# A change to a kernel

A Trainium2 kernel in raw Bass. Each change is traced through the code before it is run; then its result is given, and at the end why.

## The inputs

From the reference program:

~~~python
kernel_name = 'mk_xattn_ffn_d2_seqx_r8_7a8386'
~~~

The reference program's inputs, by name, type and shape:

~~~text
x: float32 [8, 128, 128]
ctx_768: float32 [8, 128, 96]
L0_xattn_Wq: float32 [128, 512]
L0_xattn_Wk: float32 [96, 512]
L0_xattn_Wv: float32 [96, 512]
L0_xattn_Wo: float32 [512, 128]
L0_xattn_bo: float32 [128]
L0_ffn_Wg: float32 [128, 8]
L0_ffn_W1: float32 [8, 128, 256]
L0_ffn_W2: float32 [8, 128, 256]
L0_ffn_W3: float32 [8, 256, 128]
L1_xattn_Wq: float32 [128, 128]
L1_xattn_bq: float32 [128]
L1_xattn_Wk: float32 [96, 128]
L1_xattn_bk: float32 [128]
L1_xattn_Wv: float32 [96, 128]
L1_xattn_bv: float32 [128]
L1_xattn_Wo: float32 [128, 128]
L1_xattn_bo: float32 [128]
L1_ffn_k0: bool [256, 512]
L1_ffn_k1: bool [512, 512]
L1_ffn_k2: bool [512, 128]
L1_ffn_s0: float32 []
L1_ffn_s1: float32 []
L1_ffn_s2: float32 []
~~~

## The kernel

This version passes the check below. Parts that the changes do not touch are left out, as marked.

~~~python
from contextlib import ExitStack
import concourse.bass as bass
from concourse import mybir
F32 = mybir.dt.float32
F32R = mybir.dt.float32r
I32 = mybir.dt.int32
U32 = mybir.dt.uint32
U8 = mybir.dt.uint8
ALU = mybir.AluOpType
ACT = mybir.ActivationFunctionType
X = mybir.AxisListType.X
P = 128
NB = 8
NP = NB // 2
TG = 512
NT = NB * P // TG
C = 128
CK = 96
# ... lines 19 to 22 left out
E = 8
HID = 256
NH = HID // P
# ... lines 26 to 31 left out
def f32(ap):
    return ap.bitcast(F32)
def program(nc, a, out):
    with ExitStack() as ctx:
        def sb(name, shape, dt=F32):
            return ctx.enter_context(nc.sbuf_tensor(name, shape, dt))
        def sem(name):
            return ctx.enter_context(nc.semaphore(name))
        x_sb = sb("x_sb", [P, NB, C])
        ctx_sb = sb("ctx_sb", [P, NB, CK])
# ... lines 42 to 48 stand in the diff
        stats = sb("stats", [P, NB, 6])
        meanvar = sb("meanvar", [P, NB, 2])
        ve = sb("ve", [P, NB])
# ... lines 52 to 56 left out
        xT_hi = sb("xT_hi", [P, NB * P], F32R)
        xT_lo = sb("xT_lo", [P, NB * P], F32R)
        w_raw = sb("w_raw", [P, 2, I0])
        wq0, wk0, w12 = w_raw[:, 0, :], w_raw[0:CK, 1, :], w_raw
# ... lines 61 to 78 left out
        wg = sb("wg", [C, E])
        lg = sb("lg", [P, NB, E])
# ... lines 81 to 93 left out
        w3 = sb("w3", [P, 2, NH, C])
# ... lines 95 to 111 left out
        part = sb("part", [P, 2, TG], F32R)
# ... lines 113 to 124 left out
        d0_w = sb("d0_w", [P, F1], F32R)
        d1_w = sb("d1_w", [P, F1 // P, F2], F32R)
        d2_w = sb("d2_w", [P, F2 // P, C], F32R)
        scale = sb("scale", [P, 3])
        scale2 = sb("scale2", [P, 3])
        h_c = sb("h_c", [P, 2, F1 // P, TG], F32R)
        uT = kT0[:, 0:2, :].rearrange("p t (c n) -> p t c n", c=NH)
        silu = kT0[:, 2, :].rearrange("p (c n) -> p c n", c=NH)
        relu = kT0[:, 0:2, :].rearrange("p t (c n) -> p (t c) n", c=2)
# ... lines 134 to 142 left out
        D_ORDER = ([(0, 0, m) for m in range(4)] + [(1, 0, 0), (1, 0, 1), (0, 1, 0), (0, 1, 1), (1, 0, 2), (0, 1, 2),
                    (0, 1, 3), (1, 0, 3)] + [(1, 1, m) for m in range(4)] + [(2, 0, 0), (2, 1, 0)])
        h_at = {(0, 0): h_a, (0, 1): h_b, (1, 0): h_c, (1, 1): h_a}
        yT = oT[:, :, :]
        fin = o_sb[:, :, :]
# ... lines 148 to 156 stand in the diff
        pool_step = sem("pool_step")
        ctxT_ps, ctxT_f, ctxT_h, ctxT_ok = (sem(n) for n in ("ctxT_ps", "ctxT_f", "ctxT_h", "ctxT_ok"))
        k0_ps, k0_ok, v0_ps, v0_ok = (sem(n) for n in ("k0_ps", "k0_ok", "v0_ps", "v0_ok"))
        ln_st, ln_mv, ln_nw, ln_rs, ln_xn, ln_ps, ln_hi, ln_lo, ln_f = (sem(n) for n in (
            "ln_st", "ln_mv", "ln_nw", "ln_rs", "ln_xn", "ln_ps", "ln_hi", "ln_lo", "ln_f"))
        xb0, xb1 = sem("xb0"), sem("xb1")
        a_q_ps, a_qe, a_qo, a_s, a_max, a_exp, a_pt_ps, a_pt_v, a_pt_a, a_o, a_rs, a_norm, a_oT_ps, a_oT, a_wo, a_x = (
            sem("a_" + n) for n in ("q_ps", "qe", "qo", "s", "max", "exp", "pt_ps", "pt_v", "pt_a", "o", "rs", "norm",
                                    "oT_ps", "oT", "wo", "x"))
        g_ps, g_lg, g_top, g_idx, g_f, g_d, g_e, g_s, g_w, g_pick, g_sel, g_ok = (
            sem("g_" + n) for n in ("ps", "lg", "top", "idx", "f", "d", "e", "s", "w", "pick", "sel", "ok"))
        b_hi, b_lo, b_h, b_g, b_silu, b_u, b_y, b_acc = (
            sem("b_" + n) for n in ("hi", "lo", "h", "g", "silu", "u", "y", "acc"))
        k1_ps, k1_part, k1_st, v1_ps, v1_ok = (sem(n) for n in ("k1_ps", "k1_part", "k1_st", "v1_ps", "v1_ok"))
        c_q_ps, c_part, c_q, c_k, c_qs, c_v, c_s, c_max, c_sub, c_exp, c_pt_ps, c_pt, c_o, c_ov, c_ovT, c_rs, c_norm, \
# ... lines 172 to 179 stand in the diff
        def repeated(ap):
            return ap[:, :].rearrange("c (h d) -> c h d", d=D1).unsqueeze(2).to_broadcast([ap.shape[0], H1, NS, D1])
        def row(ap, n):
            return ap.rearrange("(o c) -> o c", o=1).to_broadcast([n, ap.shape[0]])
        def diagonal(j, half, column):
            flat = v_bd[j].rearrange("p h c -> p (h c)")
            first = half * 8 * P + column
            return bass.AP(tensor=flat.tensor, offset=flat.offset + first, ap=[flat.ap[0], [P + 8, 8], [1, 8]])
        block = ctx.enter_context(nc.Block())
        @block.sync
        def _(sp):
            sp.dma_start(ctx_sb[:, :, :], A["ctx_768"].rearrange("b t c -> t b c")).then_inc(ld_ctx, 16)
            sp.dma_start(wv0[:, :], A["L0_xattn_Wv"]).then_inc(ld_v0, 16)
            sp.dma_start(x_sb[:, :, :], A["x"].rearrange("b t c -> t b c")).then_inc(ld_x, 16)
            for dst, src in ((wk0, A["L0_xattn_Wk"]), (wq0, A["L0_xattn_Wq"]),
                             (wo0[:, :, :], A["L0_xattn_Wo"].rearrange("(k p) c -> p k c", p=P)),
                             (bo0[:, :], row(A["L0_xattn_bo"], P)), (wg[:, :], A["L0_ffn_Wg"])):
                sp.dma_start(dst, src).then_inc(ld_w0, 16)
            for dst, src in ((wq1[:, :], A["L1_xattn_Wq"]), (wk1[0:CK, :], A["L1_xattn_Wk"]),
                             (wk1[CK:CK1, :], row(A["L1_xattn_bk"], 1)), (wv1[0:CK, :], A["L1_xattn_Wv"]),
                             (wv1[CK:CK1, :], row(A["L1_xattn_bv"], 1)), (bq1[:, :], row(A["L1_xattn_bq"], 2)),
                             (wo1[:, :], A["L1_xattn_Wo"]), (bo1[:, :], row(A["L1_xattn_bo"], P))):
                sp.dma_start(dst, src).then_inc(ld_w1, 16)
            for dst, src in ((k0_i[:, :, :], A["L1_ffn_k0"].rearrange("(k p) c -> p k c", p=P)),
                             (k1_i[:, :, :], A["L1_ffn_k1"].rearrange("(k p) c -> p k c", p=P)),
                             (k2_i[:, :, :], A["L1_ffn_k2"].rearrange("(k p) c -> p k c", p=P)),
# ... lines 206 to 222 stand in the diff
                             fin[:, t, :].rearrange("p (b c) -> p b c", c=C)).then_inc(stored, 16)
            sp.wait_ge(stored, 16 * NT)
        @block.gpsimd
        def _(pool):
# ... lines 227 to 233 left out
            chain(pool.memset(zero[:, :], 0.0))
# ... lines 235 to 240 left out
            chain(pool.iota(iota_e[:, :, :], [[0, NB], [1, E]], base=0, channel_multiplier=0,
# ... lines 242 to 244 left out
            for w, hi, lo in ((wk0, wk0_hi, wk0_lo), (wq0, wq0_hi, wq0_lo)):
                rows = w.shape[0]
                chain(pool.tensor_copy(hi[0:rows, :], w))
                pool.tensor_tensor(lo[0:rows, :], w, f32(hi[0:rows, :]), ALU.subtract).then_inc(split_w0, 1)
# ... lines 249 to 253 left out
            def split_repeated(w, hi, lo):
                chain(pool.tensor_copy(stacked(hi), repeated(w)))
                pool.tensor_tensor(stacked(lo), repeated(w), stacked(f32(hi)), ALU.subtract).then_inc(split_w1, 1)
            pool.wait_ge(k0_ps, NC0 * NT)
            split_repeated(wk1, wk1_hi, wk1_lo)
            pool.memset(f32(ones_r[:, :]), 1.0).then_inc(split_w1, 1)
            chain(pool.memset(block_of[:, :], 1.0))
            chain(pool.affine_select(out=block_of[:, :], in_=block_of[:, :], compare_op=ALU.is_ge, fill=0.0, base=0,
                                     pattern=[[-32, 4]], channel_multiplier=1))
# ... lines 263 to 271 stand in the diff
                pool.tensor_tensor(w12_lo[:, buf, :], w12[:, buf, :], f32(w12_hi[:, buf, :]), ALU.subtract).then_inc(b_lo, 1)
            split_expert(0, 0)
            split_expert(1, 1)
            pool.wait_ge(ld_d, 16 * 6)
            pool.tensor_scalar(d1_w[:, :, :], k1_u[:, :, :], 2.0, -1.0, ALU.mult, ALU.add).then_inc(d_w, 1)
            pool.tensor_scalar(d2_w[:, :, :], k2_u[:, :, :], 2.0, -1.0, ALU.mult, ALU.add).then_inc(d_w, 1)
            pool.wait_ge(a_q_ps, 2 * NP)
# ... lines 279 to 286 left out
            with pool.Fori(1, E // 2) as i:
                for buf in range(2):
                    split_expert(i * 2 + buf, buf)
            def stage_k(b, j):
                keys = f32(k_st[:, :, bass.ds(b * P, P)]).unsqueeze(2).to_broadcast([P, NG, 4, P])
                blocks = block_of[:, :].unsqueeze(1).unsqueeze(3).to_broadcast([P, NG, 4, P])
                pool.tensor_tensor(k_bd[:, j, :, :, :], keys, blocks, ALU.mult).then_inc(c_k, 1)
            def stage_q(b, j):
                pool.tensor_copy(q_st[:, j, :, :], f32(q_all[:, :, bass.ds(b * P, P)])).then_inc(c_qs, 1)
            def stage_v(b, j):
                for half in range(2):
                    src = v1[:, bass.ds(b, 1), 64 * half:64 * half + 64].rearrange("p o (h d) -> p (o h) d", d=D1)
# ... lines 299 to 305 stand in the diff
            for b in range(NB):
                pool.wait_ge(ln_xn, 2 * NB + b + 1)
# ... lines 308 to 313 stand in the diff
                pool.wait_ge(c_o, p * 8 - 4)
                stage_v(p * 2, 0)
                pool.wait_ge(c_s, p * 8)
# ... lines 317 to 321 left out
        def _(pe):
# ... lines 323 to 326 left out
            def ln_transposes(s, t):
                for k in range(4):
                    pe.wait_ge(ln_xn, NB * s + 4 * t + k + 1)
                    ins = pe.transpose(ps[:, LN_BANK[s][t], k * P:(k + 1) * P], xn[:, 4 * t + k, :], ident[:, :])
                ins.then_inc(ln_ps, 1)
# ... lines 332 to 347 left out
            for n in range(NC0 * NT):
# ... lines 349 to 352 left out
                sl = slice(t * TG, (t + 1) * TG)
                split3(ps[:, 2 + n % 2, :], wk0_hi[0:CK, k * P:(k + 1) * P], wk0_lo[0:CK, k * P:(k + 1) * P],
                       ctxT_hi[0:CK, sl], ctxT_lo[0:CK, sl]).then_inc(k0_ps, 1)
# ... lines 356 to 418 left out
            pe.wait_ge(ln_lo, NT)
            pe.wait_ge(ln_hi, NT)
            a_queries(0)
            pe.wait_ge(k0_ok, NC0 * NT)
# ... lines 423 to 429 left out
            with pe.Fori(1, NP - 1) as p:
                a_step(p, False, False)
            a_step(NP - 1, False, True)
# ... lines 433 to 437 left out
            def k1_keys(i, m):
                for k in range(2):
                    gs, cols = slice((2 * m + k) * P, (2 * m + k + 1) * P), bass.ds(i * 2 * P, 2 * P)
                    ins = split3(ps[:, M0 + m, k * 2 * P:(k + 1) * 2 * P], wk1_hi[:, gs], wk1_lo[:, gs],
                                 ctxT_hi[:, cols], ctxT_lo[:, cols])
                ins.then_inc(k1_ps, 1)
            def b_hidden(q, buf, t):
                for c in range(NH):
                    v = q * NH + c
                    if not (isinstance(q, int) and q == 0):
                        pe.wait_ge(b_u, v - 1)
                    sl = slice(t * TG, (t + 1) * TG)
                    for half, bank, s in ((0, c, b_h), (HID, 2 + c, b_g)):
# ... lines 451 to 457 stand in the diff
                        ins = pe.matmul(ps[:, 4 + slot, k * C:(k + 1) * C], uT[:, slot, c, k * P:(k + 1) * P],
                                        w3[:, buf, c, :], start=(c == 0), stop=(c == NH - 1))
                ins.then_inc(b_y, 1)
            pe.wait_ge(ln_lo, 2 + 1)
            pe.wait_ge(b_lo, 1)
            pe.wait_ge(v1_ok, NT)
            b_hidden(0, 0, 0)
            ln_transposes(1, 1)
            pe.wait_ge(ln_f, NT)
            for b in range(NB):
                ins = pe.matmul(ps[:, 5, b * E:(b + 1) * E], xT[:, b * P:(b + 1) * P], wg[:, :], start=True, stop=True)
            ins.then_inc(g_ps, 1)
            pe.wait_ge(ln_lo, 2 * NT)
            pe.wait_ge(split_w1, 3)
# ... lines 472 to 500 stand in the diff
                pe.wait_ge(ln_lo, 2 * NT + t + 1)
                pe.wait_ge(ln_hi, 2 * NT + t + 1)
                if n > NG:
                    pe.wait_ge(c_q, n)
                gs, sl = slice(g * P, (g + 1) * P), slice(t * TG, (t + 1) * TG)
                split3(ps[:, bank, :], wq1_hi[:, gs], wq1_lo[:, gs], xT_hi[:, sl], xT_lo[:, sl], stop=False)
# ... lines 507 to 529 left out
            def c_values(p, u, first):
                j, half = u // 4, u % 4 // 2
                pe.wait_ge(c_pt, p * 8 + (u + 1))
                if u % 4 == 0:
                    pe.wait_ge(c_v, p * 4 + (2 * j + 2))
                    if not (first and isinstance(p, int)):
                        pe.wait_ge(c_x, p * 2 + (j - 1))
                    elif j == 1:
                        pe.wait_ge(c_q, NG * NT)
                for h in range(4):
                    hh = 4 * (u % 4) + h
                    ins = pe.matmul(ps[:, M0 + j, half * P:(half + 1) * P], v_bd[j][:, hh, :],
                                    sh1T[:, u % 4, h * P:(h + 1) * P], start=(hh % 8 == 0), stop=(hh % 8 == 7))
                ins.then_inc(c_o, 1)
            def c_tail(b, j, stage):
                if stage == 0:
                    pe.wait_ge(c_ov, b + 1)
                    for half in range(2):
                        ins = pe.transpose(ps[:, M0 + j, (2 + half) * P:(3 + half) * P], ov[:, half * P:(half + 1) * P],
                                           ident[:, :])
                    ins.then_inc(c_ovT, 1)
                elif stage == 1:
                    pe.wait_ge(c_norm, b + 1)
                    pe.transpose(ps[:, M0 + j, 0:P], o1[:, :], ident[:, :]).then_inc(c_oT_ps, 1)
# ... lines 554 to 559 stand in the diff
                        c_queries(NG + u)
                    if not (last and u + 3 >= 8):
                        c_scores(p, u + 3)
                    if not (last and u == 7):
                        c_turn(p, u + 1)
                    c_values(p, u, first)
                    if u < 3 and not first:
# ... lines 567 to 577 stand in the diff
            with pe.Fori(1, NP - 1) as p:
# ... lines 579 to 614 stand in the diff
                act.activation(xT_hi[:, sl], ps[:, LN_BANK[s][t], :], ACT.Copy).then_inc(ln_hi, 1)
                if s == 1:
                    act.activation(xT[:, sl], ps[:, LN_BANK[s][t], :], ACT.Copy).then_inc(ln_f, 1)
            for t in range(NT):
                act.wait_ge(ctxT_ps, t + 1)
                act.activation(ctxT[0:CK, t * TG:(t + 1) * TG], ps[0:CK, t, :], ACT.Copy).then_inc(ctxT_f, 1)
            act.wait_ge(const_ok, 3)
            act.wait_ge(ctxT_f, NT)
            for t in range(NT):
                sl = slice(t * TG, (t + 1) * TG)
                act.activation(ctxT_hi[:, sl], ctxT[:, sl], ACT.Copy).then_inc(ctxT_h, 1)
            for b in range(NB):
                act.wait_ge(v0_ps, b + 1)
                act.activation(v0[:, b, :], ps[:, 4 + b % 2, :], ACT.Copy).then_inc(v0_ok, 1)
                if b >= NB - NT:
                    ln_hi_copy(0, b - (NB - NT))
            def a_query_copy(n):
                act.wait_ge(zeros_ok, 1)
                for m in range(2):
                    act.wait_ge(a_q_ps, n + m + 1)
                    act.activation(q_od[64:P, 2 * m:2 * m + 2, :],
                                   ps[64:P, M0 + m, :].rearrange("p (k t) -> p k t", k=2), ACT.Copy,
                                   scale=D0 ** -0.5).then_inc(a_qo, 1)
            def a_exp_heads(p, j):
                act.wait_ge(a_max, p * 2 + j + 1)
                for h in range(H0):
                    ins = act.activation(probs[:, j, h, :], ps[:, 2 * j + h // 4, (h % 4) * P:(h % 4 + 1) * P], ACT.Exp,
                                         bias=negmax[:, j, h:h + 1], scale=1.0, accum_out=sums[:, j, h:h + 1])
                ins.then_inc(a_exp, 1)
            def a_oT_copy(p, j):
                act.wait_ge(a_oT_ps, p * 2 + j + 1)
                act.activation(oT[:, j, :], ps[:, M0 + j, :], ACT.Copy).then_inc(a_oT, 1)
            def a_step(p, last):
                a_exp_heads(p, 1)
                if not last:
                    a_query_copy(p * 2 + 2)
                act.wait_ge(a_pt_ps, p * 2 + 2)
                act.activation(probsT[:, 1, 4:8, :].rearrange("p h k -> p (h k)"), ps[:, 5, :], ACT.Copy).then_inc(a_pt_a, 1)
                a_oT_copy(p, 0)
                a_oT_copy(p, 1)
                if last:
                    ln_hi_copy(1, 0)
                else:
                    a_exp_heads(p + 1, 0)
            a_query_copy(0)
            a_exp_heads(0, 0)
# ... lines 661 to 666 stand in the diff
                               ACT.Copy).then_inc(v1_ok, 1)
            def b_silu_step(q):
                for c in range(NH):
                    v = q * NH + c
                    act.wait_ge(b_h, v + 1)
                    if not (isinstance(q, int) and q == 0):
                        act.wait_ge(b_u, v - 1)
                    act.activation(silu[:, c, :], ps[:, c, :], ACT.Silu).then_inc(b_silu, 1)
            def k1_signed(i, m):
                act.wait_ge(k1_ps, i * 2 + (m + 1))
# ... lines 677 to 698 stand in the diff
                    act.wait_ge(c_q, n - 1)
# ... lines 700 to 705 stand in the diff
            def c_exp_unit(p, u):
                act.wait_ge(c_sub, p * 8 + (u + 1))
                act.activation(sh1[:, u % 4, :], sh1[:, u % 4, :], ACT.Exp, scale=D1 ** -0.5).then_inc(c_exp, 1)
            def c_turn_copy(p, u):
                act.wait_ge(c_pt_ps, p * 8 + (u + 1))
                act.activation(sh1T[:, u % 4, :], ps[:, 4 + u % 2, :], ACT.Copy).then_inc(c_pt, 1)
            def c_tail(b, j, stage):
                if stage == 0:
                    act.wait_ge(c_o, b * 4 + 4)
                    act.activation(ov[:, :], ps[:, M0 + j, 0:2 * P], ACT.Copy).then_inc(c_ov, 1)
                elif stage == 2:
                    act.wait_ge(c_oT_ps, b + 1)
                    act.activation(o1T[:, :], ps[:, M0 + j, 0:P], ACT.Copy).then_inc(c_oT, 1)
            def c_step(p, first, last):
                for u in range(8):
# ... lines 721 to 724 left out
                    if first and u < 4:
                        c_query_signed(NG + u)
                    if not (last and u + 2 >= 8):
# ... lines 728 to 733 stand in the diff
            c_step(0, True, False)
            with act.Fori(1, NP - 1) as p:
# ... lines 736 to 757 stand in the diff
            def ln_stats(b):
                dve.bn_stats(stats[:, b:b + 1, :].rearrange("p o s -> p (o s)") if isinstance(b, int) else
                             stats[:, bass.ds(b, 1), :].rearrange("p o s -> p (o s)"),
                             x_sb[:, b, :] if isinstance(b, int) else
                             x_sb[:, bass.ds(b, 1), :].rearrange("p o c -> p (o c)")).then_inc(ln_st, 1)
# ... lines 763 to 766 left out
            def ln_root(s, t):
                bs = slice(4 * t, 4 * t + 4)
# ... lines 769 to 774 left out
                newton(dve.tensor_scalar(rs[:, bs].bitcast(I32), nt[:, bs].bitcast(I32), -1.0, float(RSQRT_SEED), ALU.mult, ALU.add))
                newton(dve.tensor_tensor(nt[:, bs], rs[:, bs], rs[:, bs], ALU.mult))
                newton(dve.tensor_tensor(nu[:, bs], nt[:, bs], ve[:, bs], ALU.mult))
                newton(dve.scalar_tensor_tensor(nt[:, bs], nu[:, bs], -10.0 / 3, nu[:, bs], ALU.add, ALU.mult))
                newton(dve.scalar_tensor_tensor(rs[:, bs], nt[:, bs], 5.0, rs[:, bs], ALU.add, ALU.mult))
                newton(dve.tensor_tensor(nt[:, bs], rs[:, bs], rs[:, bs], ALU.mult))
                newton(dve.scalar_tensor_tensor(nu[:, bs], nt[:, bs], -0.5 * 0.375 ** 3, ve[:, bs], ALU.mult, ALU.mult))
                newton(dve.scalar_tensor_tensor(rs[:, bs], nu[:, bs], 1.5 * 0.375, rs[:, bs], ALU.add, ALU.mult))
            def ln_scale(t):
                for b in range(4 * t, 4 * t + 4):
                    dve.tensor_scalar(xn[:, b, :], x_sb[:, b, :], meanvar[:, b, 0:1], rs[:, b:b + 1],
                                      ALU.subtract, ALU.mult).then_inc(ln_xn, 1)
            def ln_low(s, t):
                dve.wait_ge(ln_hi, NT * s + t + 1)
                if s == 1:
                    dve.wait_ge(ln_f, t + 1)
                sl = slice(t * TG, (t + 1) * TG)
                dve.tensor_tensor(xT_lo[:, sl], ps[:, LN_BANK[s][t], :], f32(xT_hi[:, sl]), ALU.subtract).then_inc(ln_lo, 1)
# ... lines 793 to 797 left out
            for t in range(NT):
                dve.wait_ge(ctxT_h, t + 1)
                sl = slice(t * TG, (t + 1) * TG)
                dve.tensor_tensor(ctxT_lo[:, sl], ctxT[:, sl], f32(ctxT_hi[:, sl]), ALU.subtract).then_inc(ctxT_ok, 1)
# ... lines 802 to 804 left out
            dve.tensor_tensor(d0_w[:, :], k0_u[:, 0, :], k0_u[:, 1, :], ALU.subtract).then_inc(d_w, 1)
            dve.tensor_scalar(scale2[:, :], scale[:, :], 2.0, None, ALU.mult).then_inc(masks, 1)
            dve.wait_ge(masks, 1)
            dve.tensor_scalar(scale2[:, 0:1], scale2[:, 0:1], 2.0, None, ALU.mult).then_inc(masks, 1)
            dve.wait_ge(const_ok, 4)
            dve.tensor_scalar(bit_i[:, 0:1], row_i[:, :], 4, 1, ALU.logical_shift_right, ALU.bitwise_and).then_inc(masks, 1)
            dve.tensor_scalar(bit_i[:, 1:2], row_i[:, :], 3, 1, ALU.logical_shift_right, ALU.bitwise_and).then_inc(masks, 1)
            dve.tensor_scalar(bit_i[:, 2:3], row_i[:, :], 0, 1, ALU.logical_shift_right, ALU.bitwise_and).then_inc(masks, 1)
            dve.wait_ge(masks, 5)
            dve.tensor_copy(is_lo[:, :], bit_i[:, :]).then_inc(masks, 1)
            dve.wait_ge(masks, 6)
            dve.tensor_scalar(sign[:, :], is_lo[:, :], -2.0, 1.0, ALU.mult, ALU.add).then_inc(masks, 1)
            dve.wait_ge(masks, 7)
            dve.wait_ge(ld_w1, 16 * 8)
            dve.tensor_scalar(bq1_r[:, :], bq1[:, :], sign[0:2, 2:3], None, ALU.mult).then_inc(masks, 1)
            dve.wait_ge(masks, 8)
            dve.scalar_tensor_tensor(bq1_p[:, :], bq1[:, :], is_lo[0:2, 2:3], f32(bq1_r[:, :]), ALU.mult, ALU.add).then_inc(masks, 1)
            dve.wait_ge(masks, 9)
            dve.tensor_copy(stacked(bq1_s), repeated(bq1_p)).then_inc(masks, 1)
            for t in range(NT):
                ln_low(0, t)
            for n in range(NC0 * NT):
                k, t = n // NT, n % NT
                dve.wait_ge(k0_ps, n + 1)
                dve.tensor_copy(kT0[:, k, t * TG:(t + 1) * TG], ps[:, 2 + n % 2, :]).then_inc(k0_ok, 1)
            def a_query_copy(n):
                for m in range(2):
                    dve.wait_ge(a_q_ps, n + m + 1)
                    dve.tensor_scalar(q_ev[0:64, 2 * m:2 * m + 2, :],
                                      ps[0:64, M0 + m, :].rearrange("p (k t) -> p k t", k=2), D0 ** -0.5, None,
                                      ALU.mult).then_inc(a_qe, 1)
# ... lines 836 to 844 left out
            def a_normalise(p, j):
# ... lines 846 to 849 left out
                dve.tensor_tensor(o_sb[:, j, :].rearrange("p (h d) -> p h d", d=D0),
                                  ps[:, 2 * j, :].rearrange("p (h d) -> p h d", d=D0),
                                  rsum[:, j, :].unsqueeze(2).to_broadcast([P, H0, D0]), ALU.mult).then_inc(a_norm, 1)
            def a_residual(p, j):
                dve.wait_ge(a_wo, p * 2 + j + 1)
                xs = x_sb[:, bass.ds(p * 2 + j, 1), :].rearrange("p o c -> p (o c)")
                dve.tensor_tensor(xs, ps[:, M0 + j, 0:C], xs, ALU.add).then_inc(a_x, 1)
# ... lines 857 to 891 left out
            def b_gate(q, slot):
                for c in range(NH):
                    v = q * NH + c
                    dve.wait_ge(b_silu, v + 1)
                    dve.wait_ge(b_g, v + 1)
                    dve.tensor_tensor(uT[:, slot, c, :], ps[:, 2 + c, :], silu[:, c, :], ALU.mult).then_inc(b_u, 1)
            def b_add(q, slot, e, t, before):
                dve.wait_ge(b_y, q + 1)
                dve.wait_ge(b_acc, before)
                for k in range(4):
                    b = 4 * t + k
                    ins = dve.scalar_tensor_tensor(x_sb[:, b, :], ps[:, 4 + slot, k * C:(k + 1) * C],
                                                   comb[:, bass.ds(e, 1), b:b + 1].rearrange("p o b -> p (o b)"),
                                                   x_sb[:, b, :], ALU.mult, ALU.add)
                ins.then_inc(b_acc, 1)
            def k1_stack(i, m):
                dve.wait_ge(k1_part, i * 2 + (m + 1))
                dve.scalar_tensor_tensor(k_st[:, 2 * m:2 * m + 2, bass.ds(i * 2 * P, 2 * P)],
                                         ps[:, M0 + m, :].rearrange("p (g n) -> p g n", g=2), is_lo[:, 1:2],
                                         f32(part[:, m, :]).rearrange("p (g n) -> p g n", g=2),
                                         ALU.mult, ALU.add).then_inc(k1_st, 1)
            b_gate(0, 0)
            dve.wait_ge(g_ps, 1)
            dve.tensor_copy(lg[:, :, :].rearrange("p b e -> p (b e)"), ps[:, 5, 0:NB * E]).then_inc(g_lg, 1)
# ... lines 916 to 919 left out
                dve.wait_ge(g_top, b + 1)
                dve.max_index(topi[:, b, :], top[:, b, :], lg[:, b, :]).then_inc(g_idx, 1)
            dve.wait_ge(g_top, NB)
# ... lines 923 to 928 stand in the diff
            dve.wait_ge(g_w, 2)
            for k in range(2):
                dve.tensor_tensor(pick[:, k, :, :], iota_e[:, :, :], topf[:, :, k:k + 1].to_broadcast([P, NB, E]),
                                  ALU.is_equal).then_inc(g_pick, 1)
            for k in range(2):
                dve.wait_ge(g_pick, k + 1)
                dve.tensor_tensor(picked[:, k, :, :], pick[:, k, :, :], gw[:, k, :].unsqueeze(2).to_broadcast([P, NB, E]),
                                  ALU.mult).then_inc(g_sel, 1)
            dve.wait_ge(g_sel, 2)
            for t in range(NT):
                bs = slice(4 * t, 4 * t + 4)
                dve.tensor_tensor(comb[:, :, bs].rearrange("p e b -> p b e"), picked[:, 0, bs, :], picked[:, 1, bs, :],
# ... lines 941 to 947 stand in the diff
                b_add(q + 1, 1, e, 1, q + 2)
                b_gate(q + 3, 1)
                k1_stack(i, 1)
# ... lines 951 to 960 stand in the diff
            b_add(q + 2, 0, E - 1, 0, q + 3)
# ... lines 962 to 972 stand in the diff
            def c_query_stack(n):
                g, t = n % NG, n // NG
                dve.wait_ge(c_part, n + 1)
                dve.scalar_tensor_tensor(q_all[:, g, t * TG:(t + 1) * TG], ps[:, g if t == 0 else M0 + 1, :],
                                         is_lo[:, 0:1], f32(part[:, n % 2, :]), ALU.mult, ALU.add).then_inc(c_q, 1)
            ln_root(2, 1)
# ... lines 979 to 985 stand in the diff
                src = ps[:, u % 4, :].rearrange("p (h k) -> p h k", k=P)
                dve.tensor_reduce(negmax1[:, u % 4, :], src, X, ALU.max, negate=True).then_inc(c_max, 1)
                if not (isinstance(p, int) and n < 4):
                    dve.wait_ge(c_pt_ps, n - 3)
                dve.wait_ge(c_max, n + 1)
                dve.tensor_tensor(sh1[:, u % 4, :].rearrange("p (h k) -> p h k", k=P), src,
                                  negmax1[:, u % 4, :].unsqueeze(2).to_broadcast([P, 4, P]), ALU.add).then_inc(c_sub, 1)
            def c_tail(b, j, stage):
                if stage == 1:
                    dve.wait_ge(c_ovT, b + 1)
                    o = ps[:, M0 + j, 2 * P:4 * P].rearrange("p (a s h d) -> p a s h d", a=2, s=2, d=D1)
                    dve.reciprocal(rsum1[:, :].rearrange("p (a h) -> p a h", a=2), o[:, :, 1, :, 0]).then_inc(c_rs, 1)
                    dve.wait_ge(c_rs, b + 1)
                    dve.tensor_tensor(o1[:, :].rearrange("p (a h d) -> p a h d", a=2, d=D1), o[:, :, 0, :, :],
                                      rsum1[:, :].rearrange("p (a h) -> p a h", a=2).unsqueeze(3)
                                      .to_broadcast([P, 2, 8, D1]), ALU.mult).then_inc(c_norm, 1)
                elif stage == 3:
                    dve.wait_ge(c_wo, b + 1)
                    xs = x_sb[:, bass.ds(b, 1), :].rearrange("p o c -> p (o c)")
                    dve.tensor_tensor(xs, ps[:, M0 + j, P:P + C], xs, ALU.add).then_inc(c_x, 1)
                    dve.wait_ge(c_x, b + 1)
                    ln_stats(b)
            def c_step(p, first, last):
                for u in range(8):
                    if u < 4 and not first:
                        c_tail(p * 2 - 1, 1, u)
                    if first and u < 4:
# ... lines 1013 to 1043 stand in the diff
                                  x_sb[:, 4 * t:4 * t + 4, :].rearrange("p b c -> p (b c)"), ALU.add).then_inc(d_x, 1)
_INS = ['x', 'ctx_768', 'L0_xattn_Wq', 'L0_xattn_Wk', 'L0_xattn_Wv', 'L0_xattn_Wo', 'L0_xattn_bo', 'L0_ffn_Wg',
        'L0_ffn_W1', 'L0_ffn_W2', 'L0_ffn_W3', 'L1_xattn_Wq', 'L1_xattn_bq', 'L1_xattn_Wk', 'L1_xattn_bk',
        'L1_xattn_Wv', 'L1_xattn_bv', 'L1_xattn_Wo', 'L1_xattn_bo', 'L1_ffn_k0', 'L1_ffn_k1', 'L1_ffn_k2',
# ... lines 1048 to 1067 left out
~~~

## The check

Each version is built for the chip and then run in the instruction-level simulator with its race detector on. The run must end, and the outputs must be finite and agree with the reference within bounds. A version can fail by a data race, a semaphore race, a deadlock, NaN or inf, wrong values, a read of memory that it has not written, or a refusal by the build. The simulator fills memory that was never written with NaN and refuses most reads of bytes that still belong to an earlier tile. The race detector takes semaphore waits and drains, with what follows from them, as order. Queue order serves between TensorE's matmuls and transposes, except in the row-tile case below; on another engine it does not order a compute instruction's write after an earlier compute instruction's read, whatever the distance. It also counts as data races, when nothing orders them, two engines on one PSUM bank and 32-partition quadrant, reads included; two matmuls from different row tiles of one tiling mode into one bank and quadrant; and two Pool instructions in which different Q7 cores both read or both write the same 16 partitions, the cores being counted from each operand's start partition. A wait on an engine's compute instruction covers its earlier compute instructions. Most reads of SBUF or PSUM bytes last written under another tensor's name are refused, padding included.

## Change 1, to the kernel above

~~~diff
--- before.py
+++ after.py
@@ -42,7 +42,7 @@
         ident = sb("ident", [P, P])
         ones = sb("ones", [P, P])
         zero = sb("zero", [P, 1])
-        silu_warm = sb("silu_warm", [P, 1])
+        warm = sb("warm", [P, 1])
         ctxT = sb("ctxT", [CK1, NB * P])
         ctxT_hi = sb("ctxT_hi", [CK1, NB * P], F32R)
         ctxT_lo = sb("ctxT_lo", [CK1, NB * P], F32R)
@@ -148,9 +148,10 @@
         ps = ctx.enter_context(nc.psum_tensor("ps", [P, 8, 512], F32))
         M0 = 6
         NK1 = 2 * NP
-        LN_BANK = ((M0, M0 + 1), (4, M0 + 1), (M0, M0 + 1), (M0, M0 + 1))
+        LN_BANK = ((M0, M0 + 1), (4, M0 + 1), (M0, M0 + 1), (0, M0 + 1))
         ld_x, ld_ctx, ld_v0, ld_w0, ld_w1, ld_d = (sem(n) for n in ("ld_x", "ld_ctx", "ld_v0", "ld_w0", "ld_w1", "ld_d"))
-        ld_e = [sem("ld_e0"), sem("ld_e1")]
+        ld_up = [sem("ld_up0"), sem("ld_up1")]
+        ld_down = [sem("ld_down0"), sem("ld_down1")]
         stored = sem("stored")
         const_ok, zeros_ok, split_w0, split_w1, masks = (sem(n) for n in (
             "const_ok", "zeros_ok", "split_w0", "split_w1", "masks"))
@@ -172,8 +173,8 @@
             c_oT_ps, c_oT, c_wo, c_x = (
                 sem("c_" + n) for n in ("q_ps", "part", "q", "k", "qs", "v", "s", "max", "sub", "exp", "pt_ps", "pt", "o",
                                         "ov", "ovT", "rs", "norm", "oT_ps", "oT", "wo", "x"))
-        d_w, d_ps, d_relu, d_hi, d_lo, d_y, d_yT_ps, d_x = (
-            sem("d_" + n) for n in ("w", "ps", "relu", "hi", "lo", "y", "yT_ps", "x"))
+        d_w, d_ps, d_relu_a, d_relu_v, d_yT, d_hi, d_lo, d_y, d_yT_ps, d_x = (
+            sem("d_" + n) for n in ("w", "ps", "relu_a", "relu_v", "yT", "hi", "lo", "y", "yT_ps", "x"))
         A = a
         def stacked(ap):
             return ap[:, :].rearrange("c (h p d) -> c h p d", p=NS, d=D1)
@@ -206,17 +207,21 @@
                              (scale[:, 0:1], row(A["L1_ffn_s0"], P)), (scale[:, 1:2], row(A["L1_ffn_s1"], P)),
                              (scale[:, 2:3], row(A["L1_ffn_s2"], P))):
                 sp.dma_start(dst, src).then_inc(ld_d, 16)
-            def load_expert(e, buf):
-                sp.dma_start(w12[:, buf, 0:HID], A["L0_ffn_W1"][bass.ds(e, 1)].rearrange("o p h -> p (o h)")).then_inc(ld_e[buf], 16)
-                sp.dma_start(w12[:, buf, HID:2 * HID], A["L0_ffn_W2"][bass.ds(e, 1)].rearrange("o p h -> p (o h)")).then_inc(ld_e[buf], 16)
-                sp.dma_start(w3[:, buf, :, :], A["L0_ffn_W3"][bass.ds(e, 1)].rearrange("o (k p) c -> p (o k) c", p=P)).then_inc(ld_e[buf], 16)
+            def load_up(e, buf):
+                sp.dma_start(w12[:, buf, 0:HID], A["L0_ffn_W1"][bass.ds(e, 1)].rearrange("o p h -> p (o h)")).then_inc(ld_up[buf], 16)
+                sp.dma_start(w12[:, buf, HID:2 * HID], A["L0_ffn_W2"][bass.ds(e, 1)].rearrange("o p h -> p (o h)")).then_inc(ld_up[buf], 16)
+            def load_down(e, buf):
+                sp.dma_start(w3[:, buf, :, :], A["L0_ffn_W3"][bass.ds(e, 1)].rearrange("o (k p) c -> p (o k) c", p=P)).then_inc(ld_down[buf], 16)
             sp.wait_ge(split_w0, 2)
-            load_expert(0, 0)
-            load_expert(1, 1)
+            for buf in range(2):
+                load_up(buf, buf)
+                load_down(buf, buf)
             with sp.Fori(1, E // 2) as i:
                 for buf in range(2):
+                    sp.wait_ge(b_lo, i * 2 + (buf - 1))
+                    load_up(i * 2 + buf, buf)
                     sp.wait_ge(b_y, i * 4 + (2 * buf - 2))
-                    load_expert(i * 2 + buf, buf)
+                    load_down(i * 2 + buf, buf)
             for t in range(NT):
                 sp.wait_ge(d_x, t + 1)
                 sp.dma_start(out[t * 4:t * 4 + 4].rearrange("b t c -> t b c"),
@@ -263,9 +268,9 @@
             chain(pool.affine_select(out=block_of[:, :], in_=block_of[:, :], compare_op=ALU.is_ge, fill=0.0, base=31,
                                      pattern=[[32, 4]], channel_multiplier=-1))
             def split_expert(e, buf):
-                pool.wait_ge(ld_e[buf], (e - buf) * 24 + 48)
+                pool.wait_ge(ld_up[buf], (e - buf) * 16 + 32)
                 if not isinstance(e, int) or e >= 2:
-                    pool.wait_ge(b_y, e * 2 - 2)
+                    pool.wait_ge(b_g, e * 4 - 4)
                 pool.tensor_tensor(w12_hi[:, buf, :], w12[:, buf, :], zero[:, :].to_broadcast([P, 2 * HID]),
                                    ALU.add).then_inc(b_hi, 1)
                 pool.wait_ge(b_hi, e + 1)
@@ -299,7 +304,7 @@
                     pool.tensor_copy(diagonal(j, half, 0), src).then_inc(c_v, 1)
             pool.wait_ge(zeros_ok, 7)
             pool.wait_ge(v1_ok, NT)
-            pool.wait_ge(k1_st, NK1)
+            pool.wait_ge(k1_st, 2)
             for j in range(2):
                 stage_k(j, j)
                 stage_v(j, j)
@@ -308,6 +313,7 @@
                 pool.tensor_tensor(x_sb[:, b, :], x_sb[:, b, :], bo1[:, :], ALU.add).then_inc(xb1, 1)
             with pool.Fori(1, NP) as p:
                 pool.wait_ge(c_s, p * 8 - 4)
+                pool.wait_ge(k1_st, NK1)
                 stage_k(p * 2, 0)
                 pool.wait_ge(c_q, NG * NT)
                 stage_q(p * 2, 0)
@@ -451,7 +457,8 @@
                         w = slice(half + c * P, half + (c + 1) * P)
                         split3(ps[:, bank, :], w12_hi[:, buf, w], w12_lo[:, buf, w],
                                xT_hi[:, sl], xT_lo[:, sl]).then_inc(s, 1)
-            def b_down(q, slot, buf):
+            def b_down(q, slot, buf, i):
+                pe.wait_ge(ld_down[buf], i * 16 + 16)
                 pe.wait_ge(b_u, q * NH + NH)
                 for k in range(4):
                     for c in range(NH):
@@ -472,29 +479,29 @@
             with pe.Fori(0, NP - 1) as i:
                 b_hidden(i * 4 + 1, 0, 1)
                 k1_keys(i, 0)
-                b_down(i * 4, 0, 0)
+                b_down(i * 4, 0, 0, i)
                 pe.wait_ge(b_lo, i * 2 + 2)
                 b_hidden(i * 4 + 2, 1, 0)
-                b_down(i * 4 + 1, 1, 0)
+                b_down(i * 4 + 1, 1, 0, i)
                 b_hidden(i * 4 + 3, 1, 1)
                 k1_keys(i, 1)
-                b_down(i * 4 + 2, 0, 1)
+                b_down(i * 4 + 2, 0, 1, i)
                 pe.wait_ge(b_lo, i * 2 + 3)
                 b_hidden(i * 4 + 4, 0, 0)
-                b_down(i * 4 + 3, 1, 1)
+                b_down(i * 4 + 3, 1, 1, i)
             q = 2 * E - 4
             b_hidden(q + 1, 0, 1)
-            k1_keys(NP - 1, 0)
-            k1_keys(NP - 1, 1)
-            b_down(q, 0, 0)
+            b_down(q, 0, 0, NP - 1)
             pe.wait_ge(b_lo, E)
             b_hidden(q + 2, 1, 0)
-            b_down(q + 1, 1, 0)
-            b_down(q + 2, 0, 1)
+            b_down(q + 1, 1, 0, NP - 1)
+            b_down(q + 2, 0, 1, NP - 1)
             b_hidden(q + 3, 1, 1)
-            b_down(q + 3, 1, 1)
-            pe.wait_ge(k1_st, NK1)
+            k1_keys(NP - 1, 0)
+            b_down(q + 3, 1, 1, NP - 1)
+            pe.wait_ge(k1_st, NK1 - 1)
             ln_transposes(2, 0)
+            k1_keys(NP - 1, 1)
             def c_queries(n):
                 g, t = n % NG, n // NG
                 bank = g if t == 0 else M0 + 1
@@ -554,6 +561,25 @@
                 else:
                     pe.wait_ge(c_oT, b + 1)
                     pe.matmul(ps[:, M0 + j, P:P + C], o1T[:, :], wo1[:, :], start=True, stop=True).then_inc(c_wo, 1)
+            def d_unit(n):
+                layer, t, m = D_ORDER[n]
+                sl, ms = slice(t * TG, (t + 1) * TG), slice(m * P, (m + 1) * P)
+                if n == 0:
+                    pe.wait_ge(d_w, 3)
+                if layer == 0:
+                    pe.wait_ge(ln_lo, 3 * NT + t + 1)
+                    pe.wait_ge(ln_hi, 3 * NT + t + 1)
+                    terms = [(d0_w[:, ms], xx[:, sl]) for xx in (xT_hi, xT_lo)]
+                else:
+                    pe.wait_ge(d_lo, D_ORDER.index((layer - 1, t, 3)) + 1)
+                    w = d1_w if layer == 1 else d2_w
+                    h = h_at[layer - 1, t]
+                    terms = [(w[:, k, ms], h[:, part, k, :]) for k in range(4) for part in range(2)]
+                if n >= 4:
+                    pe.wait_ge(d_relu_a if n % 2 == 0 else d_relu_v, (n - 4) // 2 + 1)
+                for i, (w_, x_) in enumerate(terms):
+                    ins = pe.matmul(ps[:, (n + 1) % 4, :], w_, x_, start=(i == 0), stop=(i == len(terms) - 1))
+                ins.then_inc(d_ps, 1)
             def c_step(p, first, last):
                 for u in range(8):
                     if first and u < 4:
@@ -567,11 +593,16 @@
                         c_tail(p * 2 - 1, 1, u)
                     if 4 <= u < 7:
                         c_tail(p * 2, 0, u - 4)
+                    if last and u == 4:
+                        ln_transposes(3, 0)
+                    if last and u >= 6:
+                        d_unit(u - 6)
             pe.wait_ge(masks, 10)
             for n in range(NG):
                 c_queries(n)
             for u in range(3):
                 c_scores(0, u)
+            pe.wait_ge(k1_st, NK1)
             ln_transposes(2, 1)
             c_turn(0, 0)
             c_step(0, True, False)
@@ -579,36 +610,23 @@
                 c_step(p, False, False)
             c_step(NP - 1, False, True)
             c_tail(NB - 1, 1, 0)
-            pe.wait_ge(c_x, NB - 1)
-            ln_transposes(3, 0)
+            d_unit(2)
+            d_unit(3)
             c_tail(NB - 1, 1, 1)
             c_tail(NB - 1, 1, 2)
-            pe.wait_ge(d_w, 3)
-            for n, (layer, t, m) in enumerate(D_ORDER):
-                sl, ms = slice(t * TG, (t + 1) * TG), slice(m * P, (m + 1) * P)
+            for n in range(4, len(D_ORDER)):
                 if n == 4:
                     ln_transposes(3, 1)
-                if layer == 0:
-                    pe.wait_ge(ln_lo, 3 * NT + t + 1)
-                    pe.wait_ge(ln_hi, 3 * NT + t + 1)
-                    terms = [(d0_w[:, ms], xx[:, sl]) for xx in (xT_hi, xT_lo)]
-                else:
-                    pe.wait_ge(d_lo, D_ORDER.index((layer - 1, t, 3)) + 1)
-                    w = d1_w if layer == 1 else d2_w
-                    h = h_at[layer - 1, t]
-                    terms = [(w[:, k, ms], h[:, part, k, :]) for k in range(4) for part in range(2)]
-                if n >= 4:
-                    pe.wait_ge(d_relu, n - 3)
-                for i, (w_, x_) in enumerate(terms):
-                    ins = pe.matmul(ps[:, n % 4, :], w_, x_, start=(i == 0), stop=(i == len(terms) - 1))
-                ins.then_inc(d_ps, 1)
+                d_unit(n)
             for t in range(NT):
-                pe.wait_ge(d_relu, 16 + t + 1)
+                pe.wait_ge(d_yT, t + 1)
                 for k in range(4):
                     ins = pe.transpose(ps[:, 4 + t, k * P:(k + 1) * P], yT[:, t, k * P:(k + 1) * P], ident[:, :])
                 ins.then_inc(d_yT_ps, 1)
         @block.scalar
         def _(act):
+            def table(function):
+                act.activation(warm[:, :], zero[:, :], function)
             def ln_hi_copy(s, t):
                 act.wait_ge(ln_ps, NT * s + t + 1)
                 sl = slice(t * TG, (t + 1) * TG)
@@ -661,6 +679,7 @@
             with act.Fori(0, NP - 1) as p:
                 a_step(p, False)
             a_step(NP - 1, True)
+            table(ACT.Silu)
             for k in range(NT):
                 act.wait_ge(v1_ps, k + 1)
                 act.activation(v1[:, 4 * k:4 * k + 4, :], ps[:, 1 + 2 * k, :].rearrange("p (b c) -> p b c", c=C),
@@ -677,22 +696,22 @@
                 act.activation(part[:, m, :], ps[:, M0 + m, :], ACT.Copy, scale=sign[:, 1:2]).then_inc(k1_part, 1)
             b_silu_step(0)
             ln_hi_copy(1, 1)
+            b_silu_step(1)
             act.wait_ge(g_d, 1)
             act.activation(gw[:, 1, :], gd[:, :], ACT.Sigmoid).then_inc(g_w, 1)
-            act.activation(silu_warm[:, :], zero[:, :], ACT.Silu)
+            table(ACT.Silu)
             act.wait_ge(masks, 10)
             with act.Fori(0, NP - 1) as i:
-                b_silu_step(i * 4 + 1)
                 k1_signed(i, 0)
                 b_silu_step(i * 4 + 2)
                 b_silu_step(i * 4 + 3)
                 k1_signed(i, 1)
                 b_silu_step(i * 4 + 4)
-            b_silu_step(2 * E - 3)
-            k1_signed(NP - 1, 0)
-            k1_signed(NP - 1, 1)
+                b_silu_step(i * 4 + 5)
             b_silu_step(2 * E - 2)
             b_silu_step(2 * E - 1)
+            table(ACT.Exp)
+            k1_signed(NP - 1, 0)
             def c_query_signed(n):
                 act.wait_ge(c_q_ps, n + 1)
                 if n >= 2:
@@ -700,6 +719,7 @@
                 act.activation(part[:, n % 2, :], ps[:, n if n < NG else M0 + 1, :], ACT.Copy,
                                scale=sign[:, 0:1]).then_inc(c_part, 1)
             ln_hi_copy(2, 0)
+            k1_signed(NP - 1, 1)
             for n in range(NG):
                 c_query_signed(n)
             ln_hi_copy(2, 1)
@@ -728,6 +748,20 @@
                         c_exp_unit(p, u + 2)
                     if not (last and u == 7):
                         c_turn_copy(p, u + 1)
+                    if last and u == 5:
+                        ln_hi_copy(3, 0)
+            def d_evacuate(n):
+                layer, t, m = D_ORDER[n]
+                act.wait_ge(d_ps, n + 1)
+                if n == 0:
+                    act.wait_ge(masks, 3)
+                act.activation(h_at[layer, t][:, 0, m, :], ps[:, (n + 1) % 4, :], ACT.Relu,
+                               scale=scale2[:, layer:layer + 1]).then_inc(d_hi, 1)
+                if n % 2 == 0:
+                    if n >= 4:
+                        act.wait_ge(d_lo, n - 3)
+                    act.activation(relu[:, n % 4, :], ps[:, (n + 1) % 4, :], ACT.Relu,
+                                   scale=scale2[:, layer:layer + 1]).then_inc(d_relu_a, 1)
             c_exp_unit(0, 0)
             c_exp_unit(0, 1)
             c_turn_copy(0, 0)
@@ -736,22 +770,15 @@
                 c_step(p, False, False)
             c_step(NP - 1, False, True)
             c_tail(NB - 1, 1, 0)
-            ln_hi_copy(3, 0)
+            d_evacuate(0)
             c_tail(NB - 1, 1, 2)
-            act.wait_ge(masks, 3)
-            for n, (layer, t, m) in enumerate(D_ORDER[:16]):
+            for n in range(1, 16):
                 if n == 4:
                     ln_hi_copy(3, 1)
-                act.wait_ge(d_ps, n + 1)
-                act.activation(h_at[layer, t][:, 0, m, :], ps[:, n % 4, :], ACT.Relu,
-                               scale=scale2[:, layer:layer + 1]).then_inc(d_hi, 1)
-                if n >= 4:
-                    act.wait_ge(d_lo, n - 3)
-                act.activation(relu[:, n % 4, :], ps[:, n % 4, :], ACT.Relu,
-                               scale=scale2[:, layer:layer + 1]).then_inc(d_relu, 1)
+                d_evacuate(n)
             for t in range(NT):
                 act.wait_ge(d_ps, 16 + t + 1)
-                act.activation(yT[:, t, :], ps[:, t, :], ACT.Copy, scale=scale[:, 2:3]).then_inc(d_relu, 1)
+                act.activation(yT[:, t, :], ps[:, 1 + t, :], ACT.Copy, scale=scale[:, 2:3]).then_inc(d_yT, 1)
         @block.vector
         def _(dve):
             nwt = [0]
@@ -923,6 +950,7 @@
             dve.tensor_tensor(gd[:, :], top[:, :, 1], top[:, :, 0], ALU.subtract).then_inc(g_d, 1)
             dve.wait_ge(g_idx, NB)
             dve.tensor_copy(topf[:, :, :], topi[:, :, :]).then_inc(g_f, 1)
+            b_gate(1, 1)
             dve.wait_ge(g_w, 1)
             dve.tensor_scalar(gw[:, 0, :], gw[:, 1, :], -1.0, 1.0, ALU.mult, ALU.add).then_inc(g_w, 1)
             dve.wait_ge(g_f, 1)
@@ -941,7 +969,6 @@
                                   ALU.add).then_inc(b_acc, 1)
             with dve.Fori(0, NP - 1) as i:
                 q, e = i * 4, i * 2
-                b_gate(q + 1, 1)
                 k1_stack(i, 0)
                 b_add(q, 0, e, 0, q + 1)
                 b_gate(q + 2, 0)
@@ -951,10 +978,8 @@
                 b_add(q + 2, 0, e + 1, 0, q + 3)
                 b_gate(q + 4, 0)
                 b_add(q + 3, 1, e + 1, 1, q + 4)
+                b_gate(q + 5, 1)
             q = 2 * E - 4
-            b_gate(q + 1, 1)
-            k1_stack(NP - 1, 0)
-            k1_stack(NP - 1, 1)
             b_add(q, 0, E - 2, 0, q + 1)
             b_gate(q + 2, 0)
             b_add(q + 1, 1, E - 2, 1, q + 2)
@@ -962,11 +987,13 @@
             dve.wait_ge(b_acc, q + 5)
             for b in range(4):
                 ln_stats(b)
+            b_gate(q + 3, 1)
+            k1_stack(NP - 1, 0)
             ln_root(2, 0)
-            b_gate(q + 3, 1)
             ln_scale(0)
             b_add(q + 3, 1, E - 1, 1, q + 4)
             ln_low(2, 0)
+            k1_stack(NP - 1, 1)
             dve.wait_ge(b_acc, q + 6)
             for b in range(4, NB):
                 ln_stats(b)
@@ -979,7 +1006,6 @@
             for n in range(NG):
                 c_query_stack(n)
             ln_scale(1)
-            ln_low(2, 1)
             def c_shift(p, u):
                 n = p * 8 + u
                 dve.wait_ge(c_s, n + 1)
@@ -1013,31 +1039,47 @@
                         c_query_stack(NG + u)
                     if not (last and u + 3 >= 8):
                         c_shift(p, u + 3)
-                    if last and u == 5:
+                    if last and u == 3:
                         ln_root(3, 0)
-                    if last and u == 7:
                         ln_scale(0)
                     if u >= 4:
                         c_tail(p * 2, 0, u - 4)
-            for u in range(3):
-                c_shift(0, u)
+                    if last and u == 5:
+                        ln_low(3, 0)
+            c_shift(0, 0)
+            ln_low(2, 1)
+            c_shift(0, 1)
+            c_shift(0, 2)
             dve.wait_ge(xb1, NB)
             c_step(0, True, False)
             with dve.Fori(1, NP - 1) as p:
                 c_step(p, False, False)
             c_step(NP - 1, False, True)
             c_tail(NB - 1, 1, 1)
-            ln_low(3, 0)
             c_tail(NB - 1, 1, 3)
+            def d_low(n):
+                layer, t, m = D_ORDER[n]
+                h = h_at[layer, t]
+                dve.wait_ge(d_hi, n + 1)
+                if n % 2 == 0:
+                    dve.wait_ge(d_relu_a, n // 2 + 1)
+                else:
+                    if n >= 4:
+                        dve.wait_ge(d_lo, n - 3)
+                    dve.tensor_scalar(relu[:, n % 4, :], ps[:, (n + 1) % 4, :], scale2[:, layer:layer + 1], 0.0,
+                                      ALU.mult, ALU.max).then_inc(d_relu_v, 1)
+                    dve.wait_ge(d_relu_v, n // 2 + 1)
+                dve.tensor_tensor(h[:, 1, m, :], relu[:, n % 4, :], f32(h[:, 0, m, :]), ALU.subtract).then_inc(d_lo, 1)
+            d_low(0)
+            d_low(1)
             ln_root(3, 1)
+            d_low(2)
+            d_low(3)
             ln_scale(1)
-            for n, (layer, t, m) in enumerate(D_ORDER[:16]):
+            for n in range(4, 16):
                 if n == 4:
                     ln_low(3, 1)
-                dve.wait_ge(d_hi, n + 1)
-                dve.wait_ge(d_relu, n + 1)
-                h = h_at[layer, t]
-                dve.tensor_tensor(h[:, 1, m, :], relu[:, n % 4, :], f32(h[:, 0, m, :]), ALU.subtract).then_inc(d_lo, 1)
+                d_low(n)
             for t in range(NT):
                 dve.wait_ge(d_yT_ps, t + 1)
                 dve.tensor_tensor(fin[:, t, :], ps[:, 4 + t, :],
~~~

### Trace

1. Hunks in order.
 - `silu_warm` becomes `warm`, same shape.
 - `LN_BANK[3]` becomes (0, 7). `ld_e` splits into `ld_up` and `ld_down`.
 - `d_relu` splits into `d_relu_a`, `d_relu_v` and `d_yT`.
 - SP: w12 reload gated by `b_lo`, w3 reload by `b_y`.
 - Pool: `split_expert` waits on `ld_up` and `b_g`; the early `k1_st` wait drops to 2, and NK1 = 8 is waited inside the loop.
 - PE: `b_down` waits `ld_down`; `k1_keys(3,0)` and `k1_keys(3,1)` move later; `k1_st` is waited for 7, then 8 after `c_scores`; `d_unit` is new, with bank (n+1)%4; `ln_transposes(3,0)` moves into the last `c_step`.
 - ACT: `table` calls, `b_silu_step(1)` hoisted, `k1_signed` moved, `d_evacuate`.
 - DVE: `b_gate(1,1)` hoisted, `k1_stack` moved, `ln_low(2,1)` moved, `d_low`.

2. Expert loads. Can w12 be overwritten before its split? Expert e = 2i+buf waits `b_lo` ≥ e-1, which is the split of e-2. For e=2 that is 1, for e=5 it is 4, for e=7 it is 6. The low split itself waits `b_hi`, so both reads are covered.
 `ld_up[buf]` is waited for (e-buf)*16+32: e=0 gives 32, e=4 gives 96 (three experts of 32), e=7 gives 128. Each is the full total, as the Trainium skill's DMA page requires when several DMAs share a semaphore.
 `ld_down` gives 16, 32, 48, 64 for i=0..3, one load each.
 `b_g` ≥ 4e-4 is every hidden unit through expert e-2, so w12_hi and w12_lo are free.
 `load_down` needs `b_y` ≥ 2e-2, both downs of e-2. These close.

3. Could the SP queue deadlock, with `load_up(e+1)` sitting behind `load_down(e)`? PE needs `b_lo` 2i+3 (expert 2i+2) before hidden 4i+4. That load sits behind `load_down(2i+1)`, gated by `b_y` 4i, which earlier downs supply. There is no cycle.

4. Hoisted unit 1. ACT's `b_silu_step(1)` needs `b_h` 3 and 4, from `b_hidden(1)` at the PE loop head, which waits `b_u` 1 and 2 from `b_gate(0,0)`. DVE has issued `g_d` before `b_gate(1,1)`, and ACT reaches `g_d` after silu(1). The gate waits only `b_silu` and `b_g`, so the chain moves.
 In a middle trip, i=1, DVE ends with `b_gate(9,1)` after `b_add(7,1)`, so uT slot 1 is free. The last trip, i=2, gates unit 13, matching `b_hidden(q + 1)` with q=12. Bank 5 at `b_down(1)`: DVE's logit copy precedes gate 1, whose `b_u` is waited.

5. Does the repeated write of `warm` race with itself? ACT later waits on `b_u`, which follows a later ACT increment, and a wait on a compute instruction covers earlier compute ones. `zero` was covered by `const_ok` 3. Closed.

6. `stage_k(j, j)` after `k1_st` ≥ 2: b=0 and 1 read k_st columns 0 to 255. `k1_stack(0,0)` and `k1_stack(0,1)` write exactly columns 0 to 255 for all four groups. Whether k_bd shares bytes with something live is in left-out lines.

7. The tail of phase B. PE: `k1_keys(3,0)` (bank 6), `b_down(15)`, `pe.wait_ge(k1_st, NK1 - 1)` = 7, `ln_transposes(2,0)` (bank 6), `k1_keys(3,1)` (bank 7), then masks and `c_queries(0..3)` (banks 0..3). Bank 6: count 7 is `k1_stack(3,0)`, so the transposes are safe. Bank 7 was last read by `k1_stack(2,1)`, which DVE ran before later gates that PE waited on. Banks close.

8. What of the SBUF buffer `part`? `k1_signed(3,1)` writes `part[:, 1, :]` and `k1_stack(3,1)` on DVE reads it. Next on ACT, `c_query_signed(n)` writes `part[:, n % 2, :]`, so n=1 writes the same 512 columns. The old PE waited `k1_st` 8 before any `c_queries`; now the 8 comes only after `c_scores`. Which wait keeps ACT's n=1 write behind DVE's read?
 - ACT: `k1_signed(3,1)`, then n=0: `act.wait_ge(c_q_ps, 1)`, then n=1: `act.wait_ge(c_q_ps, 2)`. The guard `if n >= 2` skips the `c_q` wait for both.
 - PE before `c_q_ps` 2: `k1_st` ≥ 7, masks 10, and in `c_queries(1)` `ln_lo` ≥ 2*2+0+1 = 5 and `ln_hi` ≥ 5. The guard `n > NG` skips `c_q`.
 - DVE order: `b_add(15)`, `ln_low(2, 0)` (`ln_lo` = 5), then `k1_stack(3,1)` (`k1_st` = 8). The value 5 is raised by the instruction ahead of the stack, so it does not cover the stack.

9. Do the other waits help? Count 7 is `k1_stack(3,0)`, earlier still; it protects `part[:, 0, :]` for n=0 only. `k1_part` 8 releases the stack, and nothing comes back from it to ACT before n=1. `ln_hi` 5 is ACT's own. PE's queries 0 and 1 use banks 0 and 1, so no bank 7 dependency intervenes. The end of `c_queries` is among left-out lines; what is printed of it holds no `k1_st` wait, and the wait of 8 is printed only after `c_scores`.
 So the DVE read of `part[:, 1, :]` in `k1_stack(3,1)` and the ACT write in `c_query_signed(1)` are unordered. The old order had 8 before the first query, which closed exactly this pair. The n=3 write is safe: it waits `c_q` 2, and DVE's query stacks follow `k1_stack(3,1)`.

10. The remaining places. `ln_low(2,1)` after `c_shift(0,0)`: PE issues scores 0 to 2 before the transposes, so there is no cycle. `ln_transposes(3,0)` at u=4 into bank 0 comes after `c_values(4)`, whose `c_pt` implies unit 4's shift is done. `d_unit(0)` into bank 1 follows `c_values(6)`, past unit 5; `d_unit(1)` into bank 2 follows `c_values(7)`; `d_unit(2)` takes bank 3 after unit 7; `d_unit(3)` takes bank 0 after `ln_lo` 7.

11. `d_evacuate` and `d_low`. For odd n, DVE reads bank (n+1)%4 only after `d_hi` n+1, so ACT and DVE do not share the bank; the Trainium skill's PSUM page counts even read against read as a collision. Even n raises `d_relu_a` to n/2+1. `d_unit(n)` waits (n-4)//2+1 of the matching parity: n=4 gives 1, n=5 gives 1, n=15 gives 6. Units 16 and 17 land in banks 1 and 2, as `1 + t` reads.

12. Weighing. Counts, banks and progress hold in the places followed. The one open pair is `part[:, 1, :]`: DVE's last key stack reads it while ACT's second query product may overwrite it. It is a missing order whatever the timing, so a detector that works from waits should report it. Left-out lines could hide a wait, but none is printed on that path. The forecast is a data race.

Verdict before the run: it fails with a data race (chance of passing: 6 in 100).

### Result

The version failed with a data race.

~~~text
RaceCondition: Single-core race (core 0)
WRITE(part) without proper synchronization with prior op READ(part) which is DVE instruction #318, but this WRITE is only synchronized with DVE instructions through #317.
Prior Instruction I-2980 : DVE TensorScalarPtr wait:S[k1_part]>=8 out=[dt.float32r@k_st_set+2816:[[4096, 128], [1024, 2], [1, 256]]] in=[dt.float32@ps_set+3584:[[4096, 128], [1, 512]], dt.float32@is_lo_set+1:[[3, 128], [1, 1]], dt.float32@part_set+512:[[1024, 128], [1, 512]]] op0=AluOpType.mult reverse0=False op1=AluOpType.add reverse1=False apply_transpose=False is_tensor_scalar_addr=False is_scalar_tensor_tensor=True is_tensor_tensor_scan=False negate_second_output=False  update:S[k1_st]++1
Current Instruction I-2047 : ACT Activation wait:S[c_q_ps]>=2 out=[dt.float32r@part_set+512:[[1024, 128], [1, 512]]] in=[dt.float32@ps_set+512:[[4096, 128], [1, 512]], 0, dt.float32@sign_set:[[3, 128], [1, 1]], 0] func=ActivationFunctionType.Copy  update:S[c_part]++1
~~~

## Trying a fix

Step 8 found this fault. The refused write is ACT I-2047, `c_query_signed(1)`, released by `c_q_ps` 2. The prior read is DVE instruction #318, I-2980, `k1_stack(3,1)`, on the same `part` columns from 512. ACT is synchronized with DVE only through #317 and needs `k1_st` 8.

~~~diff
--- before.py
+++ after.py
@@ -717,4 +717,6 @@
                 if n >= 2:
                     act.wait_ge(c_q, n - 1)
+                elif n == 1:
+                    act.wait_ge(k1_st, NK1)
                 act.activation(part[:, n % 2, :], ps[:, n if n < NG else M0 + 1, :], ACT.Copy,
                                scale=sign[:, 0:1]).then_inc(c_part, 1)
~~~

Count 8 of `k1_st` is raised by the very read that the write must follow, so the pair is ordered. It needs only `k1_part` 8, which ACT has issued before, so no cycle forms. Query 0 stays covered by PE's wait for 7, queries from 2 on by `c_q`. The remaining risk is a fault hidden behind the first, mainly in the reordered last `c_step` and `d_unit` part, where some buffers are declared in left-out lines. Chance of passing: 84 in 100.

The patched version passed the check.

The run confirms the cure: ACT's second query write now waits for count 8, raised by the reading stack itself, and the reordered last `c_step` and `d_unit` part passed with it (not run on a chip). The wait covers only n == 1, so the change keeps its moved key work; ACT gives up just the overlap of that write with `k1_stack(3,1)`. PE could instead wait for `k1_st` 8 before `c_queries(1)`, which would hold its products as well.

## Why change 1 failed

The rule comes from the check: a wait on an engine's compute instruction covers that one and its earlier compute instructions, not the next.

Before the change, PE waited `k1_st` for NK1 ahead of every query, so `c_q_ps` carried the completion of both stacks' reads to ACT.

On a chip harm is possible: the Trainium skill's architecture page calls unsynchronised access by two engines to the same memory a real hazard. An early ACT write would put query data into the last key columns.

The trace in hindsight. The forecast was right. Step 8 decided it with "it does not cover the stack". Step 9 has one slip: it says that count 7 protects `part[:, 0, :]` "for n=0 only", but the same PE wait also precedes the n=2 write, which has `c_q` 1 besides. Its doubt about the left-out end of `c_queries` is settled: no wait hidden there orders the pair. Step 6 left the sharing of k_bd's bytes to left-out lines; the patched version keeps that early `stage_k` wait and passed, so the check found nothing there. The other recounted numbers hold: `b_g` 4e-4, `ld_up` 32, 96 and 128, and the `d_relu_a` and `d_relu_v` waits 1, 1 and 6. No second fault showed.

To carry over. When a wait is moved later or its count is lowered, list every buffer it guarded, SBUF staging halves as well as PSUM banks. For each, check that the next conflicting access is still ordered after the earlier one, directly or through another engine's wait: between compute instructions, unless an explicit drain, or the queue order between TensorE's matmuls and transposes (row tiles apart), serves, some count waited for on the way must be raised by the earlier access itself or by something ordered after it.
